# GpSimd queue of the edge phase: a counting semaphore ahead of the row fetches, and the issue of the indirect accumulate DMAs

A Trainium2 kernel in raw Bass, reviewed for correctness before it was run.

## The reference

~~~python
import numpy as np
import jax
import jax.numpy as jnp
def _softmax(x, axis=-1):
    return jax.nn.softmax(x, axis=axis)
def _gelu(x):
    return jax.nn.gelu(x, approximate=True)
def _silu(x):
    return jax.nn.silu(x)
def _sigmoid(x):
    return jax.nn.sigmoid(x)
def _layernorm(x, axis=-1, eps=1e-05):
    m = jnp.mean(x, axis=axis, keepdims=True)
    v = jnp.var(x, axis=axis, keepdims=True)
    return (x - m) / jnp.sqrt(v + eps)
def _scatter_add(tgt, idx, src, axis=0):
    return tgt.at[idx].add(src)
def _segment_sum(src, seg, n):
    return jax.ops.segment_sum(src, seg, n)
kernel_name = 'mk_gnn_preln_d2_gnn_r32_e9fbed'
def setup_inputs(seed: int=0):
    np.random.seed(seed)
    _w = jnp.asarray
    def _rec_inputs():
        import jax
        import jax.numpy as jnp
        _gk = jax.random.key(seed)
        x = -0.0005121 + 1.001 * jax.random.normal(jax.random.fold_in(_gk, 1), (3125, 64), jnp.float32)
        src = jax.random.randint(jax.random.fold_in(_gk, 2), (100000,), 0, 3125, jnp.int32)
        dst = jnp.minimum((3125 * jax.random.uniform(jax.random.fold_in(_gk, 3), (100000,)) ** 2.0).astype(jnp.int32), 99999)
        _o = jnp.argsort(dst, stable=True)
        src = src[_o]
        dst = dst[_o]
        edge_weight = jax.random.uniform(jax.random.fold_in(_gk, 12), (100000,), jnp.float32, 0.0, 0.999998)
        return (x, src, dst, edge_weight)
    x, src, dst, edge_weight = _rec_inputs()
    def _L0_gnn_setup():
        import jax, jax.numpy as jnp
        import numpy as np
        N_NODES = 50000
        N_EDGES = 25000
        D_FEAT = 64
        HIDDEN = 128
        def _ebm(edge_input, t, W1, b1, Wt, bt, W2, b2):
            t_emb = jax.nn.silu(t[:, None] * Wt + bt)
            h = jax.nn.silu(edge_input @ W1 + t_emb + b1)
            return h @ W2 + b2
        key = jax.random.key(seed)
        ks = jax.random.split(key, 8)
        x = jax.random.normal(ks[0], (N_NODES, D_FEAT), dtype=jnp.float32)
        edge_index = jax.random.randint(ks[1], (2, N_EDGES), 0, N_NODES, dtype=jnp.int64)
        t = jax.random.uniform(ks[2], (N_EDGES,), dtype=jnp.float32)
        s1 = 1.0 / np.sqrt(2 * D_FEAT)
        s2 = 1.0 / np.sqrt(HIDDEN)
        W1 = jax.random.normal(ks[3], (2 * D_FEAT, HIDDEN), dtype=jnp.float32) * s1
        b1 = jnp.zeros((HIDDEN,), dtype=jnp.float32)
        Wt = jax.random.normal(ks[4], (1, HIDDEN), dtype=jnp.float32)
        bt = jnp.zeros((HIDDEN,), dtype=jnp.float32)
        W2 = jax.random.normal(ks[5], (HIDDEN, 2 * D_FEAT), dtype=jnp.float32) * s2
        b2 = jnp.zeros((2 * D_FEAT,), dtype=jnp.float32)
        return {'x': x, 'edge_index': edge_index, 't': t, 'W1': W1, 'b1': b1, 'Wt': Wt, 'bt': bt, 'W2': W2, 'b2': b2}
    _L0_gnn_all = _L0_gnn_setup()
    _L0_gnn_in = {k: v for k, v in _L0_gnn_all.items() if k in ('W1', 'b1', 'Wt', 'bt', 'W2', 'b2')}
    del _L0_gnn_all
    def _L1_gnn_setup():
        import jax, jax.numpy as jnp
        import numpy as np
        N_NODES = 50000
        N_EDGES = 25000
        IN_DIM = 64
        OUT_DIM = 64
        ALPHA = 0.2
        key = jax.random.key(seed)
        k1, k2, k3, k4 = jax.random.split(key, 4)
        x = jax.random.normal(k1, (N_NODES, IN_DIM), dtype=jnp.float32)
        edge_index = jax.random.randint(k2, (2, N_EDGES), 0, N_NODES, dtype=jnp.int64)
        W = jax.random.normal(k3, (OUT_DIM, IN_DIM), dtype=jnp.float32) * (1.0 / np.sqrt(IN_DIM))
        a = jax.random.normal(k4, (1, 2 * OUT_DIM), dtype=jnp.float32) * (1.0 / np.sqrt(2 * OUT_DIM))
        return {'x': x, 'edge_index': edge_index, 'W': W, 'a': a}
    _L1_gnn_all = _L1_gnn_setup()
    _L1_gnn_in = {k: v for k, v in _L1_gnn_all.items() if k in ('W', 'a')}
    del _L1_gnn_all
    return {'x': x, 'src': src, 'dst': dst, 'edge_weight': edge_weight, 'L0_gnn_W1': _L0_gnn_in['W1'], 'L0_gnn_b1': _L0_gnn_in['b1'], 'L0_gnn_Wt': _L0_gnn_in['Wt'], 'L0_gnn_bt': _L0_gnn_in['bt'], 'L0_gnn_W2': _L0_gnn_in['W2'], 'L0_gnn_b2': _L0_gnn_in['b2'], 'L1_gnn_W': _L1_gnn_in['W'], 'L1_gnn_a': _L1_gnn_in['a']}
def reference(x, src, dst, edge_weight, L0_gnn_W1, L0_gnn_b1, L0_gnn_Wt, L0_gnn_bt, L0_gnn_W2, L0_gnn_b2, L1_gnn_W, L1_gnn_a):
    import jax
    import jax.numpy as jnp
    def _L0_gnn_ref(x, edge_index, t, W1, b1, Wt, bt, W2, b2):
        import jax, jax.numpy as jnp
        import numpy as np
        N_NODES = 50000
        N_EDGES = 25000
        D_FEAT = 64
        HIDDEN = 128
        def _ebm(edge_input, t, W1, b1, Wt, bt, W2, b2):
            t_emb = jax.nn.silu(t[:, None] * Wt + bt)
            h = jax.nn.silu(edge_input @ W1 + t_emb + b1)
            return h @ W2 + b2
        row, col = (edge_index[0], edge_index[1])
        edge_input = jnp.concatenate([x[row], x[col]], axis=1)
        edge_output = _ebm(edge_input, t, W1, b1, Wt, bt, W2, b2)
        d = edge_output.shape[1] // 2
        src_update = edge_output[:, :d]
        tgt_update = edge_output[:, d:]
        update = jnp.concatenate([src_update, tgt_update], axis=0)
        idx = jnp.concatenate([row, col], axis=0)
        return jax.ops.segment_sum(update, idx, num_segments=x.shape[0])
    def _L1_gnn_ref(x, edge_index, W, a):
        import jax, jax.numpy as jnp
        import numpy as np
        N_NODES = 50000
        N_EDGES = 25000
        IN_DIM = 64
        OUT_DIM = 64
        ALPHA = 0.2
        num_nodes = x.shape[0]
        h = x @ W.T
        src, dst = (edge_index[0], edge_index[1])
        a_src = a[0, :OUT_DIM]
        a_dst = a[0, OUT_DIM:]
        e = jax.nn.leaky_relu(h[src] @ a_src + h[dst] @ a_dst, ALPHA)
        seg_max = jax.ops.segment_max(e, src, num_segments=num_nodes)
        exp_e = jnp.exp(e - seg_max[src])
        denom = jax.ops.segment_sum(exp_e, src, num_segments=num_nodes)
        attention = exp_e / denom[src]
        h_prime = jax.ops.segment_sum(attention[:, None] * h[src], dst, num_segments=num_nodes)
        return jax.nn.elu(h_prime)
    edge_index = jnp.stack([src, dst])
    h = jnp.maximum(_layernorm(x, axis=-1), 0.0)
    x = x + _L0_gnn_ref(h, edge_index, edge_weight, L0_gnn_W1, L0_gnn_b1, L0_gnn_Wt, L0_gnn_bt, L0_gnn_W2, L0_gnn_b2)
    h = jnp.maximum(_layernorm(x, axis=-1), 0.0)
    x = x + _L1_gnn_ref(h, edge_index, L1_gnn_W, L1_gnn_a)
    return x
_drawn_inputs = setup_inputs
def setup_inputs(seed=0):
    import zlib
    import numpy as np
    out = dict(_drawn_inputs(seed))
    spreads = {'L0_gnn_b1': (0.0, 0.1), 'L0_gnn_bt': (0.0, 0.1), 'L0_gnn_b2': (0.0, 0.1)}
    factors = {'L1_gnn_a': 8.0}
    for name, (base, spread) in spreads.items():
        noise = np.random.default_rng([zlib.crc32(name.encode()), seed]).standard_normal(out[name].shape)
        drawn = base * np.exp(spread * noise) if base else spread * noise
        out[name] = jnp.asarray(drawn.astype(out[name].dtype))
    for name, factor in factors.items():
        out[name] = (out[name] * factor).astype(out[name].dtype)
    return out
~~~

## The kernel before

This version passed the check below.

~~~python
from contextlib import ExitStack
import numpy as np
import concourse.bass as bass
from concourse import mybir
P = 128
F32 = mybir.dt.float32
I32 = mybir.dt.int32
ALU = mybir.AluOpType
ACT = mybir.ActivationFunctionType
AX_X = mybir.AxisListType.X
EPS = 1e-5
SLOPE = 0.2
FAR = 1e30
BANK = 512
def build(nc, x, src, dst, edge_weight, W1, b1, Wt, bt, W2, b2, W, a, identity, below, spare, out):
    N, D = x.shape
    E = src.shape[0]
    H = W1.shape[1]
    NT = (N + P - 1) // P
    REST = N - (NT - 1) * P
    EP = max(k for k in range(1, P + 1) if E % k == 0)
    ET = E // EP
    U = 4
    G = ET // U
    R = G // 2
    W_ROW = H + 1
    assert ET == U * G and G == 2 * R and U * H == BANK and U * EP <= BANK and R >= 3 and 2 * D == H
    acc_src = nc.dram_tensor("acc_src", (N + EP, W_ROW), F32, kind="Internal").ap()
    acc_dst = nc.dram_tensor("acc_dst", (N + EP, W_ROW), F32, kind="Internal").ap()
    pairs = nc.dram_tensor("pairs", (N * N + EP, 1), F32, kind="Internal").ap()
    table_p = nc.dram_tensor("table_p", (N, H), F32, kind="Internal").ap()
    table_q = nc.dram_tensor("table_q", (N, H), F32, kind="Internal").ap()
    def rows(t):
        return P if t < NT - 1 else REST
    with ExitStack() as ctx:
        def sb(name, shape, dt=F32):
            return ctx.enter_context(nc.sbuf_tensor(name, shape, dt))
        def sem(name):
            return ctx.enter_context(nc.semaphore(name))
        ident = sb("ident", [P, P])
        x_sb = sb("x_sb", [P, NT, D])
        w2_sb = sb("w2_sb", [H, 2 * D])
        b2_row = sb("b2_row", [P, 2 * D])
        w_sb = sb("w_sb", [D, D])
        a_row = sb("a_row", [P, 2 * D])
        stats = sb("stats", [P, NT, 6])
        mean_var = sb("mean_var", [P, NT, 2])
        std = sb("std", [P, NT, 1])
        rstd = sb("rstd", [P, NT, 1])
        h_sb = sb("h_sb", [P, NT, D])
        psum = [ctx.enter_context(nc.psum_tensor(f"ps{i}", [P, BANK], F32)) for i in range(8)]
        loaded = sem("loaded")
        dve_step = sem("dve_step")
        zeros_set = sem("zeros_set")
        tail_set = sem("tail_set")
        zeroed = sem("zeroed")
        std_ready = sem("std_ready")
        var_ready = sem("var_ready")
        h_ready = sem("h_ready")
        hT_ready = sem("hT_ready")
        hT_used = sem("hT_used")
        pq_ready = sem("pq_ready")
        pq_copied = sem("pq_copied")
        stored = [sem("stored_0"), sem("stored_1")]
        class Chain:
            def __init__(self):
                self.n = 0
            def __call__(self, eng, ins):
                self.n += 1
                ins.then_inc(dve_step, 1)
                eng.wait_ge(dve_step, self.n)
        chain = Chain()
        def layer_norm(dve, step, rows_in, which):
            for t in range(NT):
                last = dve.bn_stats(stats[:, t, :], rows_in[:, t, :])
            step(dve, last)
            for t in range(NT):
                last = dve.bn_aggr(mean_var[:, t, :], stats[:, t, :])
            step(dve, last)
            dve.tensor_scalar(mean_var[:, :, 1:2], mean_var[:, :, 1:2], EPS, None,
                              ALU.add).then_inc(var_ready, 1)
            dve.wait_ge(std_ready, 1 + which)
            step(dve, dve.reciprocal(rstd[:, :, :], std[:, :, :]))
            step(dve, dve.tensor_tensor(h_sb[:, :, :], rows_in[:, :, :],
                                        mean_var[:, :, 0:1].to_broadcast([P, NT, D]), ALU.subtract))
            step(dve, dve.tensor_tensor(h_sb[:, :, :], h_sb[:, :, :],
                                        rstd[:, :, :].to_broadcast([P, NT, D]), ALU.mult))
            dve.tensor_scalar(h_sb[:, :, :], h_sb[:, :, :], 0.0, None, ALU.max).then_inc(h_ready, 1)
        with ExitStack() as early:
            def esb(name, shape, dt=F32):
                return early.enter_context(nc.sbuf_tensor(name, shape, dt))
            zeros = esb("zeros", [P, N])
            w1a = esb("w1a", [D + 1, H])
            w1b = esb("w1b", [D, H])
            hT = esb("hT", [D + 1, NT, P])
            pq = esb("pq", [P, 2, 2, H])
            with nc.Block() as block:
                def copy_pq(dve, t):
                    dve.wait_ge(pq_ready, t + 1)
                    if t >= 2:
                        dve.wait_ge(stored[t % 2], 32 * (t // 2))
                    dve.tensor_copy(pq[:, t % 2, :, :].rearrange("p a h -> p (a h)"),
                                    psum[2 + t % 2][:, 0:2 * H]).then_inc(pq_copied, 1)
                @block.sync
                def _(sp):
                    full = (NT - 1) * P
                    sp.wait_ge(tail_set, 1)
                    loads = [
                        (x_sb[:, 0:NT - 1, :], x[0:full, :].rearrange("(t p) d -> p t d", p=P)),
                        (x_sb[0:REST, NT - 1, :], x[full:N, :]),
                        (ident[:, :], identity),
                        (w1a[0:D, :], W1[0:D, :]),
                        (w1a[D:D + 1, :], b1.rearrange("(o n) -> o n", o=1)),
                        (w1b[:, :], W1[D:2 * D, :]),
                        (w2_sb[:, :], W2),
                        (b2_row[:, :], b2.rearrange("(o n) -> o n", o=1).to_broadcast([P, 2 * D])),
                        (w_sb[:, :], W),
                        (a_row[:, :], a.to_broadcast([P, 2 * D])),
                    ]
                    for to, of in loads:
                        sp.dma_start(to, of).then_inc(loaded, 16)
                    assert len(loads) == 10
                    for t in range(NT):
                        n = rows(t)
                        sp.wait_ge(pq_copied, t + 1)
                        sp.dma_start(table_p[t * P:t * P + n, :], pq[0:n, t % 2, 0, :]).then_inc(stored[t % 2], 16)
                        sp.dma_start(table_q[t * P:t * P + n, :], pq[0:n, t % 2, 1, :]).then_inc(stored[t % 2], 16)
                    sp.wait_ge(stored[0], 32 * ((NT + 1) // 2))
                    sp.wait_ge(stored[1], 32 * (NT // 2))
                @block.gpsimd
                def _(pool):
                    pool.memset(zeros[:, :], 0.0).then_inc(zeros_set, 1)
                @block.scalar
                def _(act):
                    act.wait_ge(zeros_set, 1)
                    n = 0
                    for k in range(N // EP):
                        act.dma_start(pairs[k * EP * N:(k + 1) * EP * N, :].rearrange("(p c) o -> p (c o)", p=EP),
                                      zeros[0:EP, :]).then_inc(zeroed, 16)
                        n += 1
                    for acc in (acc_src, acc_dst):
                        for k in range((N + EP) // EP):
                            act.dma_start(acc[k * EP:(k + 1) * EP, :], zeros[0:EP, 0:W_ROW]).then_inc(zeroed, 16)
                            n += 1
                    act.dma_start(pairs[N * N:N * N + EP, :], zeros[0:EP, 0:1]).then_inc(zeroed, 16)
                    n += 1
                    act.wait_ge(var_ready, 1)
                    nc.scalar.activation(std[:, :, :], mean_var[:, :, 1:2], ACT.Sqrt).then_inc(std_ready, 1)
                    act.wait_ge(zeroed, 16 * n)
                @block.vector
                def _(dve):
                    dve.memset(x_sb[:, NT - 1, :], 0.0).then_inc(tail_set, 1)
                    dve.memset(hT[D:D + 1, :, :], 1.0)
                    dve.wait_ge(loaded, 160)
                    layer_norm(dve, chain, x_sb, 0)
                    for t in range(NT):
                        dve.wait_ge(hT_ready, t + 1)
                        dve.tensor_copy(hT[0:D, t, :], psum[t % 2][0:D, 0:P]).then_inc(hT_used, 1)
                        if t >= 1:
                            copy_pq(dve, t - 1)
                    copy_pq(dve, NT - 1)
                @block.tensor
                def _(pe):
                    pe.wait_ge(loaded, 160)
                    pe.wait_ge(h_ready, 1)
                    for t in range(NT + 1):
                        if t < NT:
                            if t >= 2:
                                pe.wait_ge(hT_used, t - 1)
                            pe.transpose(psum[t % 2][0:D, 0:P], h_sb[:, t, :], ident[:, :]).then_inc(hT_ready, 1)
                        if t >= 1:
                            u = t - 1
                            pe.wait_ge(hT_used, u + 1)
                            if u >= 2:
                                pe.wait_ge(pq_copied, u - 1)
                            pe.matmul(psum[2 + u % 2][:, 0:H], hT[:, u, :], w1a[:, :], start=True, stop=True)
                            pe.matmul(psum[2 + u % 2][:, H:2 * H], hT[0:D, u, :], w1b[:, :],
                                      start=True, stop=True).then_inc(pq_ready, 1)
        with ExitStack() as mid:
            def msb(name, shape, dt=F32):
                return mid.enter_context(nc.sbuf_tensor(name, shape, dt))
            src_all = msb("src_all", [EP, ET], I32)
            dst_all = msb("dst_all", [EP, ET], I32)
            t_all = msb("t_all", [EP, ET])
            wt_row = msb("wt_row", [EP, H])
            bt_row = msb("bt_row", [EP, H])
            lower = msb("lower", [EP, EP])
            spare_sb = msb("spare_sb", [EP, 3])
            key_i = msb("key_i", [EP, 2, 2, U], I32)
            key_f = msb("key_f", [EP, 2, 3, U])
            temb = msb("temb", [EP, 2, U, H])
            t_now = msb("t_now", [EP, 2, U])
            rows_p = msb("rows_p", [EP, 2, U, H])
            rows_q = msb("rows_q", [EP, 2, U, H])
            equal = msb("equal", [EP, 2, 6, U, EP])
            counts = msb("counts", [EP, 2, 6, U])
            move = msb("move", [EP, 2, 3, U])
            to_row = msb("to_row", [EP, 2, 3, U], I32)
            hid = msb("hid", [EP, 2, U, H])
            sums = msb("sums", [EP, 2, 2, U, W_ROW])
            counted = msb("counted", [EP, 2, U])
            edges_loaded = sem("edges_loaded")
            keys_ready = sem("keys_ready")
            temb_in = sem("temb_in")
            temb_out = sem("temb_out")
            keys_turned = sem("keys_turned")
            equal_ready = sem("equal_ready")
            rows_ready = sem("rows_ready")
            pre_ready = sem("pre_ready")
            hid_ready = sem("hid_ready")
            summed = sem("summed")
            sums_ready = sem("sums_ready")
            fetched = [sem("fetched_0"), sem("fetched_1")]
            added_src = sem("added_src")
            added_dst = sem("added_dst")
            added_pair = sem("added_pair")
            key_step = sem("key_step")
            pre_step = sem("pre_step")
            KEY_STEPS = 7
            def rounds(eng, work):
                work(0)
                with eng.Fori(1, R - 1) as r:
                    work(r)
                work(R - 1)
            def known(r, n):
                return isinstance(r, int) and r == n
            with nc.Block() as block:
                @block.sync
                def _(sp):
                    for to, of in (
                        (src_all[:, :], src.rearrange("(p i) -> p i", p=EP)),
                        (dst_all[:, :], dst.rearrange("(p i) -> p i", p=EP)),
                        (t_all[:, :], edge_weight.rearrange("(p i) -> p i", p=EP)),
                        (wt_row[:, :], Wt.to_broadcast([EP, H])),
                        (bt_row[:, :], bt.rearrange("(o n) -> o n", o=1).to_broadcast([EP, H])),
                        (lower[:, :], below),
                        (spare_sb[:, :], spare),
                    ):
                        sp.dma_start(to, of).then_inc(edges_loaded, 16)
                @block.gpsimd
                def _(pool):
                    def fetch(r, q):
                        g = r * 2 + q
                        pool.wait_ge(keys_ready, g + 1)
                        if not known(r, 0):
                            pool.wait_ge(hid_ready, g - 1)
                        for u in range(U):
                            for k, table, to in ((0, table_p, rows_p), (1, table_q, rows_q)):
                                pool.indirect_dma_start(
                                    to[:, q, u, :], None, table,
                                    bass.IndirectOffsetOnAxis(ap=key_i[:, q, k, u:u + 1], axis=0),
                                ).then_inc(fetched[q], 16)
                    def add(r, q):
                        g = r * 2 + q
                        pool.wait_ge(rows_ready, g + 1)
                        pool.wait_ge(sums_ready, g + 1)
                        for u in range(U):
                            for k, (onto, rows_in, done) in enumerate((
                                (acc_src, sums[:, q, 0, u, :], added_src),
                                (acc_dst, sums[:, q, 1, u, :], added_dst),
                                (pairs, counted[:, q, u:u + 1], added_pair),
                            )):
                                if not (known(r, 0) and q == u == 0):
                                    pool.wait_ge(done, (g * U + u) * 16)
                                pool.indirect_dma_start(
                                    onto, bass.IndirectOffsetOnAxis(ap=to_row[:, q, k, u:u + 1], axis=0),
                                    rows_in, None, compute_op=ALU.add,
                                ).then_inc(done, 16)
                    fetch(0, 0)
                    def work(r):
                        fetch(r, 1)
                        add(r, 0)
                        if not known(r, R - 1):
                            fetch(r + 1, 0)
                        add(r, 1)
                    rounds(pool, work)
                    for done in (added_src, added_dst, added_pair):
                        pool.wait_ge(done, 16 * ET)
                @block.vector
                def _(dve):
                    dve.wait_ge(edges_loaded, 7 * 16)
                    def keys(r, q):
                        g = r * 2 + q
                        def step(k, ins):
                            ins.then_inc(key_step, 1)
                            dve.wait_ge(key_step, g * KEY_STEPS + k)
                        cols = bass.ds(r * (2 * U) + q * U, U)
                        if not (isinstance(r, int) and r == 0):
                            for done in (added_src, added_dst, added_pair):
                                dve.wait_ge(done, (g - 1) * (U * 16))
                            dve.wait_ge(summed, g - 1)
                        dve.tensor_copy(key_i[:, q, 0, :], src_all[:, cols])
                        dve.tensor_copy(key_i[:, q, 1, :], dst_all[:, cols])
                        step(1, dve.tensor_copy(t_now[:, q, :], t_all[:, cols]))
                        dve.tensor_copy(key_f[:, q, 0:2, :], key_i[:, q, :, :]).then_inc(keys_ready, 1)
                        for u in range(U):
                            last = dve.scalar_tensor_tensor(temb[:, q, u, :], wt_row[:, :], t_now[:, q, u:u + 1],
                                                            bt_row[:, :], ALU.mult, ALU.add)
                        last.then_inc(temb_in, 1)
                        dve.wait_ge(temb_in, g + 1)
                        step(2, dve.scalar_tensor_tensor(key_f[:, q, 2, :], key_f[:, q, 0, :], float(N),
                                                         key_f[:, q, 1, :], ALU.mult, ALU.add))
                        dve.tensor_tensor(move[:, q, :, :], spare_sb[:, :].unsqueeze(2).to_broadcast([EP, 3, U]),
                                          key_f[:, q, :, :], ALU.subtract)
                        dve.wait_ge(keys_turned, g + 1)
                        for k in range(2):
                            last = dve.tensor_tensor(
                                equal[:, q, k, :, :],
                                psum[2 * k + q][0:EP, 0:U * EP].rearrange("p (u e) -> p u e", u=U),
                                key_f[:, q, k, :].unsqueeze(2).to_broadcast([EP, U, EP]), ALU.is_equal)
                        last.then_inc(equal_ready, 1)
                        dve.wait_ge(equal_ready, g + 1)
                        dve.tensor_tensor(equal[:, q, 2, :, :], equal[:, q, 0, :, :], equal[:, q, 1, :, :], ALU.mult)
                        step(3, dve.tensor_tensor(
                            equal[:, q, 3:5, :, :].rearrange("p k u e -> p (k u) e"),
                            equal[:, q, 0:2, :, :].rearrange("p k u e -> p (k u) e"),
                            lower[:, :].unsqueeze(1).to_broadcast([EP, 2 * U, EP]), ALU.mult))
                        step(4, dve.tensor_tensor(equal[:, q, 5, :, :], equal[:, q, 3, :, :], equal[:, q, 1, :, :],
                                                  ALU.mult))
                        step(5, dve.tensor_reduce(counts[:, q, :, :].rearrange("p k u -> p (k u)"),
                                                  equal[:, q, :, :, :].rearrange("p k u e -> p (k u) e"),
                                                  AX_X, ALU.add))
                        step(6, dve.scalar_tensor_tensor(move[:, q, :, :], counts[:, q, 3:6, :], 0.5,
                                                         move[:, q, :, :], ALU.is_gt, ALU.mult))
                        dve.tensor_tensor(to_row[:, q, :, :], move[:, q, :, :], key_f[:, q, :, :], ALU.add)
                        dve.tensor_copy(sums[:, q, :, :, H], counts[:, q, 0:2, :])
                        step(7, dve.tensor_copy(counted[:, q, :], counts[:, q, 2, :]))
                        dve.sem_inc(rows_ready, 1)
                    def before_silu(r, q):
                        g = r * 2 + q
                        dve.wait_ge(fetched[q], (r + 1) * (2 * U * 16))
                        dve.tensor_tensor(rows_p[:, q, :, :], rows_p[:, q, :, :], rows_q[:, q, :, :],
                                          ALU.add).then_inc(pre_step, 1)
                        dve.wait_ge(pre_step, g + 1)
                        dve.wait_ge(temb_out, g + 1)
                        dve.tensor_tensor(rows_p[:, q, :, :], rows_p[:, q, :, :], temb[:, q, :, :],
                                          ALU.add).then_inc(pre_ready, 1)
                    keys(0, 0)
                    def work(r):
                        keys(r, 1)
                        before_silu(r, 0)
                        if not known(r, R - 1):
                            keys(r + 1, 0)
                        before_silu(r, 1)
                    rounds(dve, work)
                @block.scalar
                def _(act):
                    def silu_time(r, q):
                        g = r * 2 + q
                        act.wait_ge(temb_in, g + 1)
                        nc.scalar.activation(temb[:, q, :, :], temb[:, q, :, :], ACT.Silu).then_inc(temb_out, 1)
                    def silu_hidden(r, q):
                        g = r * 2 + q
                        act.wait_ge(pre_ready, g + 1)
                        if not known(r, 0):
                            act.wait_ge(summed, g - 1)
                        nc.scalar.activation(hid[:, q, :, :], rows_p[:, q, :, :], ACT.Silu).then_inc(hid_ready, 1)
                    def take_sums(r, q):
                        g = r * 2 + q
                        act.wait_ge(summed, g + 1)
                        if not known(r, 0):
                            act.wait_ge(added_src, (g - 1) * (U * 16))
                            act.wait_ge(added_dst, (g - 1) * (U * 16))
                        for k in range(2):
                            last = nc.scalar.copy(sums[:, q, k, :, 0:H],
                                                  psum[4 + 2 * k + q][0:EP, :].rearrange("p (u h) -> p u h", u=U))
                        last.then_inc(sums_ready, 1)
                    silu_time(0, 0)
                    def work(r):
                        silu_time(r, 1)
                        silu_hidden(r, 0)
                        take_sums(r, 0)
                        if not known(r, R - 1):
                            silu_time(r + 1, 0)
                        silu_hidden(r, 1)
                        take_sums(r, 1)
                    rounds(act, work)
                @block.tensor
                def _(pe):
                    def turn_keys(r, q):
                        g = r * 2 + q
                        pe.wait_ge(keys_ready, g + 1)
                        for k in range(2):
                            for u in range(U):
                                last = pe.transpose(psum[2 * k + q][0:EP, u * EP:(u + 1) * EP],
                                                    key_f[:, q, k, u:u + 1].to_broadcast([EP, EP]),
                                                    ident[0:EP, 0:EP])
                        last.then_inc(keys_turned, 1)
                    def sum_equal(r, q):
                        g = r * 2 + q
                        pe.wait_ge(equal_ready, g + 1)
                        pe.wait_ge(hid_ready, g + 1)
                        if not known(r, 0):
                            pe.wait_ge(sums_ready, g - 1)
                        for k in range(2):
                            for u in range(U):
                                last = pe.matmul(psum[4 + 2 * k + q][0:EP, u * H:(u + 1) * H],
                                                 equal[:, q, k, u, :], hid[:, q, u, :], start=True, stop=True)
                        last.then_inc(summed, 1)
                    turn_keys(0, 0)
                    def work(r):
                        turn_keys(r, 1)
                        sum_equal(r, 0)
                        if not known(r, R - 1):
                            turn_keys(r + 1, 0)
                        sum_equal(r, 1)
                    rounds(pe, work)
        x1 = sb("x1", [P, NT, D])
        hh = sb("hh", [P, NT, D])
        from_src = sb("from_src", [P, NT])
        nodes_summed = sem("nodes_summed")
        sT_ready = sem("sT_ready")
        sT_used = sem("sT_used")
        up_ready = sem("up_ready")
        up_used = sem("up_used")
        NP = NT * P
        CH = [(c, min(BANK, NP - c)) for c in range(0, NP, BANK)]
        late = ctx.enter_context(ExitStack())
        s2_row = sb("s2_row", [P, NP])
        with ExitStack() as back:
            def bsb(name, shape, dt=F32):
                return back.enter_context(nc.sbuf_tensor(name, shape, dt))
            s_sb = bsb("s_sb", [P, 2, NT, W_ROW])
            sT = bsb("sT", [P, 2, 2, P])
            h2T = bsb("h2T", [D, NT, P])
            hhT = bsb("hhT", [D, NP])
            wT = bsb("wT", [D, D])
            a_col = bsb("a_col", [D, 1])
            a_rep = bsb("a_rep", [D, P])
            scored = bsb("scored", [P, NT, D])
            tails_set = sem("tails_set")
            col_loaded = sem("col_loaded")
            rep_ready = sem("rep_ready")
            wT_ready = sem("wT_ready")
            wT_used = sem("wT_used")
            h2T_ready = sem("h2T_ready")
            h2T_used = sem("h2T_used")
            hh_ready = sem("hh_ready")
            hh_used = sem("hh_used")
            hhT_ready = sem("hhT_ready")
            hhT_used = sem("hhT_used")
            s2_ready = sem("s2_ready")
            s2_used = sem("s2_used")
            with nc.Block() as block:
                @block.sync
                def _(sp):
                    full = (NT - 1) * P
                    sp.wait_ge(tails_set, 1)
                    for k, acc in enumerate((acc_src, acc_dst)):
                        sp.dma_start(s_sb[:, k, 0:NT - 1, :],
                                     acc[0:full, :].rearrange("(t p) w -> p t w", p=P)).then_inc(nodes_summed, 16)
                        sp.dma_start(s_sb[0:REST, k, NT - 1, :], acc[full:N, :]).then_inc(nodes_summed, 16)
                    sp.dma_start(a_col[:, :], a[0:1, D:2 * D].rearrange("o d -> d o"),
                                 allow_slow_non_contiguous=True).then_inc(col_loaded, 16)
                @block.vector
                def _(dve):
                    dve.memset(s_sb[:, :, NT - 1, :], 0.0).then_inc(tails_set, 1)
                    dve.wait_ge(nodes_summed, 64)
                    for t in range(NT):
                        dve.wait_ge(up_ready, t + 1)
                        chain(dve, dve.tensor_tensor(x1[:, t, :], psum[2 + t % 2][:, 0:D], x_sb[:, t, :], ALU.add))
                        dve.sem_inc(up_used, 1)
                        for k in range(2):
                            chain(dve, dve.scalar_tensor_tensor(
                                x1[:, t, :], b2_row[:, k * D:(k + 1) * D], s_sb[:, k, t, H:H + 1], x1[:, t, :],
                                ALU.mult, ALU.add))
                    layer_norm(dve, chain, x1, 1)
                    dve.wait_ge(col_loaded, 16)
                    dve.tensor_copy(a_rep[:, :], a_col[:, 0:1].to_broadcast([D, P])).then_inc(rep_ready, 1)
                    dve.wait_ge(wT_ready, 1)
                    dve.tensor_copy(wT[:, :], psum[4][0:D, 0:D]).then_inc(wT_used, 1)
                    for t in range(NT):
                        dve.wait_ge(h2T_ready, t + 1)
                        dve.tensor_copy(h2T[:, t, :], psum[t % 2][0:D, 0:P]).then_inc(h2T_used, 1)
                    for t in range(NT):
                        dve.wait_ge(hh_ready, t + 1)
                        dve.tensor_copy(hh[:, t, :], psum[2 + t % 2][:, 0:D]).then_inc(hh_used, 1)
                    dve.wait_ge(hh_used, NT)
                    chain(dve, dve.tensor_tensor(scored[:, :, :], hh[:, :, :],
                                                 a_row[:, 0:D].unsqueeze(1).to_broadcast([P, NT, D]), ALU.mult))
                    chain(dve, dve.tensor_reduce(from_src[:, :], scored[:, :, :], AX_X, ALU.add))
                @block.scalar
                def _(act):
                    for t in range(NT):
                        act.wait_ge(sT_ready, t + 1)
                        if t >= 2:
                            act.wait_ge(up_ready, t - 1)
                        nc.scalar.copy(sT[:, t % 2, :, :], psum[t % 2][:, 0:2 * P].rearrange("p (k n) -> p k n", k=2))\
                            .then_inc(sT_used, 1)
                    act.wait_ge(var_ready, 2)
                    nc.scalar.activation(std[:, :, :], mean_var[:, :, 1:2], ACT.Sqrt).then_inc(std_ready, 1)
                    for c, (lo, n) in enumerate(CH):
                        act.wait_ge(hhT_ready, c + 1)
                        nc.scalar.copy(hhT[:, lo:lo + n], psum[4 + c % 2][0:D, 0:n]).then_inc(hhT_used, 1)
                    for c, (lo, n) in enumerate(CH):
                        act.wait_ge(s2_ready, c + 1)
                        nc.scalar.copy(s2_row[:, lo:lo + n], psum[6 + c % 2][:, 0:n]).then_inc(s2_used, 1)
                @block.tensor
                def _(pe):
                    pe.wait_ge(nodes_summed, 64)
                    for t in range(NT + 1):
                        if t < NT:
                            if t >= 2:
                                pe.wait_ge(sT_used, t - 1)
                            for k in range(2):
                                last = pe.transpose(psum[t % 2][:, k * P:(k + 1) * P], s_sb[:, k, t, 0:H], ident[:, :])
                            last.then_inc(sT_ready, 1)
                        if t >= 1:
                            u = t - 1
                            pe.wait_ge(sT_used, u + 1)
                            if u >= 2:
                                pe.wait_ge(up_used, u - 1)
                            for k in range(2):
                                last = pe.matmul(psum[2 + u % 2][:, 0:D], sT[:, u % 2, k, :],
                                                 w2_sb[:, k * D:(k + 1) * D], start=(k == 0), stop=(k == 1))
                            last.then_inc(up_ready, 1)
                    pe.transpose(psum[4][0:D, 0:D], w_sb[:, :], ident[0:D, 0:D]).then_inc(wT_ready, 1)
                    pe.wait_ge(h_ready, 2)
                    for t in range(NT):
                        if t >= 2:
                            pe.wait_ge(h2T_used, t - 1)
                        pe.transpose(psum[t % 2][0:D, 0:P], h_sb[:, t, :], ident[:, :]).then_inc(h2T_ready, 1)
                    pe.wait_ge(wT_used, 1)
                    pe.wait_ge(h2T_used, NT)
                    for t in range(NT):
                        if t >= 2:
                            pe.wait_ge(hh_used, t - 1)
                        pe.matmul(psum[2 + t % 2][:, 0:D], h2T[:, t, :], wT[:, :], start=True, stop=True)\
                            .then_inc(hh_ready, 1)
                    for c, (lo, n) in enumerate(CH):
                        if c >= 2:
                            pe.wait_ge(hhT_used, c - 1)
                        pe.matmul(psum[4 + c % 2][0:D, 0:n], wT[:, :],
                                  h2T[:, :, :].rearrange("d t p -> d (t p)")[:, lo:lo + n], start=True, stop=True)\
                            .then_inc(hhT_ready, 1)
                    pe.wait_ge(rep_ready, 1)
                    for c, (lo, n) in enumerate(CH):
                        pe.wait_ge(hhT_used, c + 1)
                        if c >= 2:
                            pe.wait_ge(s2_used, c - 1)
                        pe.matmul(psum[6 + c % 2][:, 0:n], a_rep[:, :], hhT[:, lo:lo + n], start=True, stop=True)\
                            .then_inc(s2_ready, 1)
        cnt = sb("cnt", [P, 2, N])
        score = sb("score", [P, 2, N])
        best = sb("best", [P, 2, 4])
        total = sb("total", [P, 2, 2])
        gain = sb("gain", [P, 2, D])
        low = sb("low", [D, NP])
        act_out = sb("act_out", [D, NP])
        y = sb("y", [P, NT, D])
        cnt_loaded = [sem("cnt_loaded_0"), sem("cnt_loaded_1")]
        best_ready = sem("best_ready")
        weights_ready = sem("weights_ready")
        gain_ready = sem("gain_ready")
        spread = sem("spread")
        low_ready = sem("low_ready")
        exp_ready = sem("exp_ready")
        elu_ready = sem("elu_ready")
        yT_ready = sem("yT_ready")
        y_ready = sem("y_ready")
        scored_all = sem("scored_all")
        lrelu_ready = sem("lrelu_ready")
        written = sem("written")
        CN = [(lo, min(BANK, N - lo)) for lo in range(0, N, BANK)]
        assert len(CN) <= 7
        with nc.Block() as block:
            @block.sync
            def _(sp):
                for t in range(NT):
                    n = rows(t)
                    if t >= 2:
                        sp.wait_ge(gain_ready, t - 1)
                    sp.dma_start(cnt[0:n, t % 2, :],
                                 pairs[t * P * N:(t * P + n) * N, :].rearrange("(p d) o -> p (d o)", p=n))\
                        .then_inc(cnt_loaded[t % 2], 16)
                full = (NT - 1) * P
                sp.wait_ge(y_ready, NT)
                sp.dma_start(out[0:full, :].rearrange("(t p) d -> p t d", p=P), y[:, 0:NT - 1, :]).then_inc(written, 16)
                sp.dma_start(out[full:N, :], y[0:REST, NT - 1, :]).then_inc(written, 16)
                sp.wait_ge(written, 32)
            @block.vector
            def _(dve):
                def largest(t):
                    n, q = rows(t), t % 2
                    dve.wait_ge(cnt_loaded[q], 16 * (t // 2 + 1))
                    if t >= 2:
                        dve.wait_ge(spread, t - 1)
                    chain(dve, dve.tensor_scalar(score[0:n, q, :], cnt[0:n, q, :], 0.0, -FAR, ALU.is_equal, ALU.mult))
                    chain(dve, dve.tensor_tensor_reduce(score[0:n, q, :], score[0:n, q, :], s2_row[0:n, 0:N], 1.0,
                                                        -3.0 * FAR, ALU.add, ALU.max, best[0:n, q, 0:1]))
                    chain(dve, dve.tensor_tensor(best[0:n, q, 1:2], best[0:n, q, 0:1], from_src[0:n, t:t + 1], ALU.add))
                    chain(dve, dve.tensor_scalar(best[0:n, q, 2:3], best[0:n, q, 1:2], -SLOPE, None, ALU.mult))
                    dve.scalar_tensor_tensor(best[0:n, q, 3:4], best[0:n, q, 1:2], -1.0, best[0:n, q, 2:3],
                                             ALU.mult, ALU.min).then_inc(best_ready, 1)
                def leaky(t):
                    n, q = rows(t), t % 2
                    dve.wait_ge(scored_all, t + 1)
                    dve.scalar_tensor_tensor(score[0:n, q, :], score[0:n, q, :], SLOPE, score[0:n, q, :],
                                             ALU.mult, ALU.max).then_inc(lrelu_ready, 1)
                def weigh(t):
                    n, q = rows(t), t % 2
                    dve.wait_ge(weights_ready, t + 1)
                    chain(dve, dve.tensor_tensor_reduce(score[0:n, q, :], score[0:n, q, :], cnt[0:n, q, :], 1.0,
                                                        0.0, ALU.mult, ALU.add, total[0:n, q, 0:1]))
                    chain(dve, dve.tensor_scalar(total[0:n, q, 0:1], total[0:n, q, 0:1], 0.5, None, ALU.max))
                    chain(dve, dve.reciprocal(total[0:n, q, 1:2], total[0:n, q, 0:1]))
                    dve.tensor_scalar(gain[0:n, q, :], hh[0:n, t, :], total[0:n, q, 1:2], None,
                                      ALU.mult).then_inc(gain_ready, 1)
                largest(0)
                leaky(0)
                for t in range(NT):
                    if t + 1 < NT:
                        largest(t + 1)
                    weigh(t)
                    if t + 1 < NT:
                        leaky(t + 1)
                dve.wait_ge(spread, NT)
                dve.memset(act_out[:, N:NP], 0.0)
                for c, (lo, n) in enumerate(CN):
                    dve.tensor_scalar(low[:, lo:lo + n], psum[c][0:D, 0:n], 0.0, None, ALU.min).then_inc(low_ready, 1)
                for c, (lo, n) in enumerate(CN):
                    dve.wait_ge(exp_ready, c + 1)
                    chain(dve, dve.tensor_scalar(low[:, lo:lo + n], low[:, lo:lo + n], -1.0, None, ALU.add))
                    dve.scalar_tensor_tensor(act_out[:, lo:lo + n], psum[c][0:D, 0:n], 0.0, low[:, lo:lo + n],
                                             ALU.max, ALU.add).then_inc(elu_ready, 1)
                for t in range(NT):
                    dve.wait_ge(yT_ready, t + 1)
                    dve.tensor_tensor(y[:, t, :], psum[t % 2][:, 0:D], x1[:, t, :], ALU.add).then_inc(y_ready, 1)
            @block.scalar
            def _(act):
                for t in range(NT):
                    n, q = rows(t), t % 2
                    act.wait_ge(best_ready, t + 1)
                    nc.scalar.activation(score[0:n, q, :], score[0:n, q, :], ACT.Identity,
                                         bias=from_src[0:n, t:t + 1]).then_inc(scored_all, 1)
                    act.wait_ge(lrelu_ready, t + 1)
                    nc.scalar.activation(score[0:n, q, :], score[0:n, q, :], ACT.Exp, bias=best[0:n, q, 3:4])\
                        .then_inc(weights_ready, 1)
                for c, (lo, n) in enumerate(CN):
                    act.wait_ge(low_ready, c + 1)
                    nc.scalar.activation(low[:, lo:lo + n], low[:, lo:lo + n], ACT.Exp).then_inc(exp_ready, 1)
            @block.tensor
            def _(pe):
                for t in range(NT):
                    n, q = rows(t), t % 2
                    pe.wait_ge(gain_ready, t + 1)
                    for c, (lo, m) in enumerate(CN):
                        last = pe.matmul(psum[c][0:D, 0:m], gain[0:n, q, :], score[0:n, q, lo:lo + m],
                                         start=(t == 0), stop=(t == NT - 1))
                    last.then_inc(spread, 1)
                pe.wait_ge(elu_ready, len(CN))
                for t in range(NT):
                    if t >= 2:
                        pe.wait_ge(y_ready, t - 1)
                    pe.transpose(psum[t % 2][:, 0:D], act_out[:, t * P:(t + 1) * P], ident[0:D, 0:D])\
                        .then_inc(yT_ready, 1)
INPUTS = ["x", "src", "dst", "edge_weight", "L0_gnn_W1", "L0_gnn_b1", "L0_gnn_Wt", "L0_gnn_bt", "L0_gnn_W2",
          "L0_gnn_b2", "L1_gnn_W", "L1_gnn_a"]
def constants(N, E):
    rows = max(k for k in range(1, P + 1) if E % k == 0)
    p = np.arange(rows)
    return {
        "identity": np.eye(P, dtype=np.float32),
        "below": np.tril(np.ones((rows, rows), np.float32), -1),
        "spare": np.stack([N + p, N + p, N * N + p], 1).astype(np.float32),
    }
def kernel(**inputs):
    import concourse.bacc as bacc
    from concourse.bass_utils import run_bass_kernel_spmd
    arrays = {name: np.ascontiguousarray(inputs[name]) for name in INPUTS}
    N, D = arrays["x"].shape
    arrays |= constants(N, arrays["src"].shape[0])
    nc = bacc.Bacc("TRN2", target_bir_lowering=False, num_devices=1)
    feeds, args = {}, []
    for name, value in arrays.items():
        feeds[f"in_{name}"] = value
        args.append(nc.dram_tensor(f"in_{name}", value.shape, mybir.dt.from_np(value.dtype), kind="ExternalInput").ap())
    args.append(nc.dram_tensor("out_x", (N, D), F32, kind="ExternalOutput").ap())
    build(nc, *args)
    got = run_bass_kernel_spmd(nc, [feeds], core_ids=[0])
    return got.results[0]["out_x"]
~~~

## The change

The Pool engine gathers the projected source and destination rows of each group of edges, then scatters the summed rows and pair counts into DRAM with accumulating indirect DMAs. The change puts a separate `pool.sem_inc(pool_passed, 1)` between the waits of `fetch` and its gathers, so that the waits stand on an instruction of their own. The scatter-adds in `add` stay chained, each waiting until the previous one into the same accumulator has landed, with the very first exempt because nothing precedes it.

~~~diff
--- before.py
+++ after.py
@@ -213,8 +213,9 @@
             fetched = [sem("fetched_0"), sem("fetched_1")]
             added_src = sem("added_src")
             added_dst = sem("added_dst")
             added_pair = sem("added_pair")
+            pool_passed = sem("pool_passed")
             key_step = sem("key_step")
             pre_step = sem("pre_step")
             KEY_STEPS = 7
             def rounds(eng, work):
@@ -238,13 +239,16 @@
                     ):
                         sp.dma_start(to, of).then_inc(edges_loaded, 16)
                 @block.gpsimd
                 def _(pool):
+                    def apart(pool):
+                        pool.sem_inc(pool_passed, 1)
                     def fetch(r, q):
                         g = r * 2 + q
                         pool.wait_ge(keys_ready, g + 1)
                         if not known(r, 0):
                             pool.wait_ge(hid_ready, g - 1)
+                        apart(pool)
                         for u in range(U):
                             for k, table, to in ((0, table_p, rows_p), (1, table_q, rows_q)):
                                 pool.indirect_dma_start(
                                     to[:, q, u, :], None, table,
@@ -261,9 +265,9 @@
                                 (pairs, counted[:, q, u:u + 1], added_pair),
                             )):
                                 if not (known(r, 0) and q == u == 0):
                                     pool.wait_ge(done, (g * U + u) * 16)
-                                pool.indirect_dma_start(
+                                    pool.indirect_dma_start(
                                     onto, bass.IndirectOffsetOnAxis(ap=to_row[:, q, k, u:u + 1], axis=0),
                                     rows_in, None, compute_op=ALU.add,
                                 ).then_inc(done, 16)
                     fetch(0, 0)
~~~

## The check

The check is the build for the chip, then a run in the instruction-level simulator with its race detector on. The run must end, and the outputs must be finite and agree with the reference within bounds. The ways it can end:

A. it passes
B. a data race: two accesses to the same memory (SBUF, PSUM or DRAM) that nothing orders, a PSUM bank conflict among them
C. a semaphore race: a wait that different increments can meet, or an increment or clear that is not ordered with a wait and can change what the wait sees
D. deadlock or hang: instructions wait on each other for ever, whether the build finds the cycle, the simulator stops, or the run times out
E. NaN or inf turns up in an output or on the way
F. wrong values: finite, but they differ from the reference by more than the check allows
G. a read of memory that was never written or still holds another tile's data, or an access out of bounds
H. the build refuses the kernel: no space, an operand or instruction that the hardware rules do not allow, or a check of the builder such as low-precision accumulation
I. the chip stops the program with an error

## The review, before the run

**Sizes.** E = 100000 gives EP = 125, ET = 800, U = 4, G = 200 and R = 100. `rounds` calls `work(0)` with a Python integer, loops over r = 1..98, then calls `work(99)`.

**Scatter-add chain (highest risk).** In `add`, `pool.indirect_dma_start(` now sits at the indentation of `pool.wait_ge(done, (g * U + u) * 16)`. Both are therefore inside `if not (known(r, 0) and q == u == 0):`. The closing parenthesis is indented less, but Python ignores indentation inside parentheses, so the file parses. The condition used to exempt only the wait; it now exempts the DMA as well.

Trace `add(0, 0)`, where g = 0:
- u = 0: `known(0, 0)` is true and q == u == 0, so the body is skipped for k = 0, 1 and 2. No DMA is issued to `acc_src`, `acc_dst` or `pairs`. The three semaphores stay at 0.
- u = 1, k = 0: Pool executes `wait_ge(added_src, (0 * 4 + 1) * 16)`, which asks for 16. The semaphore holds 0.

The only increments of `added_src`, `added_dst` and `added_pair` are the `.then_inc(done, 16)` on these same DMAs. The next one on `added_src` stands behind this wait in Pool's own program order. Nothing can raise it, so Pool stops there for good.

**What the other engines do then.**
- Vector finishes `keys(0,0)`, `keys(0,1)` and `before_silu(0,0)`. It then stops in `keys(1,0)`, g = 2, at `dve.wait_ge(done, (g - 1) * (U * 16))`, which asks for 64.
- Scalar completes `take_sums(0, 0)`, then stops in `silu_time(1,0)` waiting for `temb_in` 3.
- Tensor completes `sum_equal(0,0)`, then stops in `turn_keys(1,0)` waiting for `keys_ready` 3.
- Sync has only its seven loads. The block never ends.

Even with the chain waits met, only 799 DMAs per accumulator exist. The final `pool.wait_ge(done, 16 * ET)` asks for 12800 and at most 12784 could arrive.

**Could something fail earlier?**
- `pool_passed` is incremented only by Pool, once per fetch, 200 times over a full run. Nothing waits on it, so it gives no semaphore race. `dve.sem_inc(rows_ready, 1)` already uses the same call inside the loop.
- One more semaphore leaves the kernel below the 256 on the core, of which some are reserved.
- Fetches: `fetched[q]` gets 8 × 16 = 128 per group, and `before_silu` waits for `(r + 1) * (2 * U * 16)`. The counts agree. The reuse of `rows_p` is still behind `hid_ready`, and the new increment comes after both waits.
- `to_row`, `sums` and `counted` are written before `rows_ready` and `sums_ready`, which Pool still awaits. Removing DMAs adds no access, and no engine runs past the stall to overwrite those buffers.
- PSUM: banks 0–3 hold turned keys and 4–7 hold sums, gated by `keys_turned`, `equal_ready`, `summed` and `sums_ready`. These are unchanged.
- Zeroing of `pairs` and the accumulators is awaited in the first block with `zeroed`, so no unwritten DRAM is read.
- Shapes, dtypes and numerics are untouched. The lost first column of edges would give wrong values, but execution never gets that far.

**Least trust:** the `if not (known(r, 0) and q == u == 0):` body in `add`, which now holds the increment that the next wait requires.

Chances: A 1%, B 1%, C 1%, D 94%, E 0%, F 1%, G 0%, H 2%, I 0%.

Forecast: D.

## The result

The version deadlocked.

~~~text
DeadlockException: Deadlock detected!
simulate(): machine quiescent with 25 timeline(s) still parked — deadlock:
  core 0 I-1170: parked on SemWait { wait: SyncWait { sync_type: semaphore, id: 127, ant_name: Some("added_src"), wait_mode: sem_ge_imm, wait_value: Some(64), wait_reg: None }, receive_overhead_ns: 11 }
  core 0 I-1426: parked on SemWait { wait: SyncWait { sync_type: semaphore, id: 116, ant_name: Some("temb_in"), wait_mode: sem_ge_imm, wait_value: Some(3), wait_reg: None }, receive_overhead_ns: 8 }
  core 0 I-1428: parked on DeviceAcquire { device: Engine { engine: Activation, component: WAIT_STAGE }, role: OTHER, parts: DeviceParts { mask: 65535, mode: 0 } }
  core 0 I-1430: parked on DeviceAcquire { device: Engine { engine: Activation, component: WAIT_STAGE }, role: OTHER, parts: DeviceParts { mask: 65535, mode: 0 } }
  core 0 I-1431: parked on DeviceAcquire { device: Engine { engine: Activation, component: WAIT_STAGE }, role: OTHER, parts: DeviceParts { mask: 65535, mode: 0 } }
  core 0 I-1433: parked on DeviceAcquire { device: Engine { engine: Activation, component: WAIT_STAGE }, role: OTHER, parts: DeviceParts { mask: 65535, mode: 0 } }
  core 0 I-1526: parked on DeviceAcquire { device: Engine { engine: PE, component: WAIT_STAGE }, role: OTHER, parts: DeviceParts { mask: 65535, mode: 0 } }
  core 0 I-1526: parked on SemWait { wait: SyncWait { sync_type: semaphore, id: 115, ant_name: Some("keys_ready"), wait_mode: sem_ge_imm, wait_value: Some(3), wait_reg: None }, receive_overhead_ns: 29 }
  core 0 I-1527: parked on DeviceAcquire { device: Engine { engine: PE, component: WAIT_STAGE }, role: OTHER, parts: DeviceParts { mask: 65535, mode: 0 } }
  core 0 I-1528: parked on DeviceAcquire { device: Engine { engine: PE, component: WAIT_STAGE }, role: OTHER, parts: DeviceParts { mask: 65535, mode: 0 } }
  core 0 I-1529: parked on DeviceAcquire { device: Engine { engine: PE, component: WAIT_STAGE }, role: OTHER, parts: DeviceParts { mask: 65535, mode: 0 } }
  core 0 I-1530: parked on DeviceAcquire { device: Engine { engine: PE, component: WAIT_STAGE }, role: OTHER, parts: DeviceParts { mask: 65535, mode: 0 } }
  core 0 I-1531: parked on DeviceAcquire { device: Engine { engine: PE, component: WAIT_STAGE }, role: OTHER, parts: DeviceParts { mask: 65535, mode: 0 } }
  core 0 I-1532: parked on DeviceAcquire { device: Engine { engine: PE, component: WAIT_STAGE }, role: OTHER, parts: DeviceParts { mask: 65535, mode: 0 } }
[cut]
~~~

## The repair

A later version passed the same check. Against the failing version:

~~~diff
--- before.py
+++ after.py
@@ -266,7 +266,8 @@
                             )):
                                 if not (known(r, 0) and q == u == 0):
                                     pool.wait_ge(done, (g * U + u) * 16)
-                                    pool.indirect_dma_start(
+                                    apart(pool)
+                                pool.indirect_dma_start(
                                     onto, bass.IndirectOffsetOnAxis(ap=to_row[:, q, k, u:u + 1], axis=0),
                                     rows_in, None, compute_op=ALU.add,
                                 ).then_inc(done, 16)
~~~

## Why

**The fault.** In `add`, the edit moved `pool.indirect_dma_start(` under `if not (known(r, 0) and q == u == 0):`. That condition exempts the first scatter into each accumulator from its wait, because nothing precedes it. After the edit it exempts the DMA too. The argument lines and `).then_inc(done, 16)` kept their old indentation, which Python ignores inside an open call, so the file still parses and the increment disappears along with the DMA.

**Pool, in code order.** `fetch(0, 0)` and `fetch(0, 1)` both pass, since for r = 0 the `hid_ready` wait is skipped. In `add(0, 0)`, g = 0:
- At u = 0 the body is skipped for all three accumulators. `added_src`, `added_dst` and `added_pair` stay at 0.
- At u = 1, k = 0, `pool.wait_ge(done, (g * U + u) * 16)` asks `added_src` for (0 · 4 + 1) · 16 = 16.

The only increments of `added_src` are those of these same DMAs. The next one comes after that wait in Pool's own program. Waiter and holder are therefore one engine: the wait stands ahead of the only instruction that could satisfy it.

**How the message comes about.** The other compute engines cannot go on without Pool's scatters:
- Vector runs `keys(0,0)`, `keys(0,1)` and `before_silu(0,0)`, then enters `keys(1,0)` with g = 2. Its first wait is `dve.wait_ge(done, (g - 1) * (U * 16))`, which is 64 on `added_src`. The tool prints I-1170 parked on `added_src` at 64. Pool's `add(0, 1)` contains a wait for the same value, but Pool cannot get past 16, so the parked wait is Vector's.
- `keys(1,0)` never gets past that wait, so `temb_in` and `keys_ready` stay at 2.
- Scalar finishes `take_sums(0, 0)` and waits in `silu_time(1,0)` for `temb_in` at 3. I-1426 shows this.
- Tensor finishes `sum_equal(0, 0)` and waits in `turn_keys(1,0)` for `keys_ready` at 3. I-1526 shows this.

The printed `DeviceAcquire` lines on the Activation and PE `WAIT_STAGE` with later ids read as instructions queued behind those two waits; I-1526 has such a line of its own beside its semaphore wait.

**The repair.** The line that cures it is the dedent of `pool.indirect_dma_start(`. Every (g, u, k) now issues its DMA, and the first into each accumulator issues without a wait on `done`. Before issue number g · U + u into an accumulator, exactly that many have gone out, so (g · U + u) · 16 can be reached. The total is 200 · 4 = 800 per accumulator, which matches the closing wait for 16 · ET = 12800. The three skipped scatters, one per accumulator for the same 125 edges, are back as well. This is a cure, and no check is silenced: no wait was removed or lowered.

The added `apart(pool)` inside the `if` has nothing to do with the deadlock. It only increments `pool_passed`, which nothing waits on. The version before the change had no `apart` at all, issued the DMA outside the `if`, and passed. The increment placed in `fetch` was present both in the failing version and in the passing repair, so it is not the cause either.

**Not settled.** Pool's own parked line is not among the lines printed, so its wait for 16 is derived from the code. The dedent with `apart` left only in `fetch` was not run. No run shows whether `apart` has any effect of its own.

## On a chip

On a chip the Pool queue would also wait for ever for an increment that its own later instruction was to supply, so the kernel would hang. This rests on the code; the Trainium skill, "Debugging Trainium Hangs", lists an unsatisfiable set of semaphore waits among the causes of kernel-level hangs. No chip run is shown.

## The review in hindsight

The review was right in cause and letter. The deciding step was to read the block by the indentation of `pool.indirect_dma_start(` alone, and note that "The condition used to exempt only the wait; it now exempts the DMA as well." It then evaluated `add(0, 0)` with real numbers: semaphore at 0, next wait for 16, sole incrementer behind that wait.

Its predicted stops also match the tool's lines: 64 on `added_src`, 3 on `temb_in`, 3 on `keys_ready`. It closed off the more conspicuous addition by noting that nothing waits on `pool_passed`. The remark that the skipped scatter would give wrong values was correctly ranked behind the hang, since execution never reaches an output.

## What to carry to other kernels

When a semaphore chain has a special case for its first link, check whether the condition skips the wait alone or also the instruction that carries the increment, and in the second case whether the later waits count on that increment. In an indentation change around a call that spans several lines, read the indentation of the call's first line, because the argument lines can look unmoved. Then evaluate the first trip with numbers: the value the semaphore holds, the value the next wait asks for, and whether the increment stands before or after that wait in the same queue.
